# A change to a kernel

A Trainium2 kernel in Tile for eight cores. Each change is traced through the code before it is run; then its result is given, and at the end why.

## The inputs

From the reference program:

~~~python
kernel_name = 'mk_flamingo_gated_d1_seqx_r4_e62d9c'
~~~

The reference program's inputs, by name, type and shape, before any split over the cores:

~~~text
x: bfloat16 [32, 128, 256]
ctx_1024: bfloat16 [32, 128, 256]
g_xattn: bfloat16 [1]
g_ffn: bfloat16 [1]
L0_xattn_Wt: bfloat16 [128, 128]
L0_xattn_Wp: bfloat16 [128, 128]
L0_xattn_Wg: bfloat16 [128, 128]
L0_xattn_Wz: bfloat16 [8, 16, 16]
L0_xattn_gamma: bfloat16 [128]
L0_xattn_beta: bfloat16 [128]
L0_ffn_Wq: bfloat16 [512, 256]
L0_ffn_keys: bfloat16 [4, 128, 2, 64]
L0_ffn_down_embed: bfloat16 [4096, 256]
L0_ffn_up_embed: bfloat16 [4096, 256]
L0_ffn_Wg: bfloat16 [1024, 256]
L0_ffn_Wu: bfloat16 [1024, 256]
L0_ffn_Wd: bfloat16 [256, 1024]
~~~

## The kernel

This version passes the check below.

~~~python
import concourse.bass as bass
from concourse import mybir
BF = mybir.dt.bfloat16
F32 = mybir.dt.float32
U32 = mybir.dt.uint32
U16 = mybir.dt.uint16
ALU = mybir.AluOpType
AF = mybir.ActivationFunctionType
AX = mybir.AxisListType
PSUM = bass.MemoryType.PSUM
P = 128
NB = 4
D = 256
NIX = 32
EPS = 1e-5
def input_shard_spec():
    s = (("core_a", "core_b", "hbm"), None, None)
    return {"x": s, "ctx_1024": s}
def kernel(tc, ins, outs):
    nc = tc.nc
    out = outs[0]
    V, S, T, G = nc.vector, nc.scalar, nc.tensor, nc.gpsimd
    RG = [list(range(8))]
    ET = mybir.EngineType
    with tc.tile_pool(name="const", bufs=1) as cp, tc.tile_pool(name="work", bufs=2) as wp:
        xr = ins["x"].rearrange("b c d -> c b d")
        cr = ins["ctx_1024"].rearrange("b c d -> c b d")
        xt = [cp.tile([P, 2, D], BF, name="xt%d" % i) for i in range(2)]
        ct = [cp.tile([P, 2, D], BF, name="ct%d" % i) for i in range(2)]
        wx = cp.tile([P, 3, P], BF, name="wx")
        wz = cp.tile([P, 16], BF, name="wz")
        gam = cp.tile([P, 4], BF, name="gam")
        nc.sync.dma_start(out=xt[0][:], in_=xr[:, 0:2])
        S.dma_start(out=wz[:], in_=ins["L0_xattn_Wz"].rearrange("g o c -> (g o) c"))
        nc.sync.dma_start(out=ct[0][:], in_=cr[:, 0:2])
        S.dma_start(out=wx[:, 0, :], in_=ins["L0_xattn_Wt"][:, :])
        nc.sync.dma_start(out=wx[:, 1, :], in_=ins["L0_xattn_Wp"][:, :])
        S.dma_start(out=wx[:, 2, :], in_=ins["L0_xattn_Wg"][:, :])
        nc.sync.dma_start(out=xt[1][:], in_=xr[:, 2:4])
        nc.sync.dma_start(out=ct[1][:], in_=cr[:, 2:4])
        keysT = cp.tile([P, 512], BF, name="keysT")
        wq = cp.tile([P, 4, D], BF, name="wq")
        for p in range(2):
            nc.sync.dma_start(
                out=wq[p * 64:(p + 1) * 64],
                in_=ins["L0_ffn_Wq"][p * 256:(p + 1) * 256, :].rearrange("(h n) d -> n h d", h=4),
            )
        nc.sync.dma_start_transpose(out=keysT[:], in_=ins["L0_ffn_keys"].rearrange("h k p n -> (h k) (p n)"))
        dnT = [cp.tile([P, 2, 2048], BF, name="dnT%d" % q) for q in range(2)]
        for q in range(2):
            nc.sync.dma_start_transpose(out=dnT[q][:], in_=ins["L0_ffn_down_embed"][q * 2048:(q + 1) * 2048, :])
        wgfT = cp.tile([P, 2, 1024], BF, name="wgfT")
        wufT = cp.tile([P, 2, 1024], BF, name="wufT")
        nc.sync.dma_start_transpose(out=wgfT[:], in_=ins["L0_ffn_Wg"][:, :])
        nc.sync.dma_start_transpose(out=wufT[:], in_=ins["L0_ffn_Wu"][:, :])
        wdT = cp.tile([P, 8, D], BF, name="wdT")
        nc.sync.dma_start_transpose(out=wdT[:], in_=ins["L0_ffn_Wd"][:, :])
        up = cp.tile([P, NIX, D], BF, name="up")
        nc.sync.dma_start(out=up[:], in_=ins["L0_ffn_up_embed"].rearrange("(a p) d -> p a d", p=P))
        mhalf = cp.tile([P, 8], F32, name="mhalf")
        G.memset(mhalf[:], -0.5)
        ones = cp.tile([P, P], BF, name="ones")
        G.memset(ones[:], 1.0)
        spun = cp.tile([P, 256], BF, name="spun")
        V.memset(spun[:], 0.0)
        warm = cp.tile([P, 2], F32, name="warm")
        S.activation(warm[:, 0:1], mhalf[:, 0:1], AF.Silu)
        ident = cp.tile([P, P], BF, name="ident")
        G.affine_select(out=ident[:], in_=ones[:], pattern=[[-1, P]], compare_op=ALU.is_equal, fill=0.0,
                        base=0, channel_multiplier=1)
        gm = cp.tile([P, 8, 16], BF, name="gm")
        G.affine_select(out=gm[:], in_=ones[:].rearrange("p (a b) -> p a b", b=16), pattern=[[-16, 8], [0, 16]],
                        compare_op=ALU.is_ge, fill=0.0, base=0, channel_multiplier=1)
        G.affine_select(out=gm[:], in_=gm[:], pattern=[[16, 8], [0, 16]],
                        compare_op=ALU.is_ge, fill=0.0, base=15, channel_multiplier=-1)
        for c, n in ((2, "g_xattn"), (3, "g_ffn")):
            G.dma_start(out=gam[:, c:c + 1], in_=ins[n].rearrange("(o c) -> o c", o=1).to_broadcast([P, 1]))
        for c, n in ((0, "gamma"), (1, "beta")):
            G.dma_start(out=gam[:, c:c + 1], in_=ins["L0_xattn_" + n].rearrange("(c o) -> c o", o=1))
        gm16 = cp.tile([P, P], F32, name="gm16")
        gth = cp.tile([P, 2], F32, name="gth")
        tgg = cp.tile([P, 2], F32, name="tgg")
        hnc = [cp.tile([P, D], F32, name="hnc%d" % b) for b in range(NB)]
        hnT = [cp.tile([P, 2, 2 * P], BF, name="hnT%d" % i) for i in range(2)]
        AT = cp.tile([P, 2, 1024], BF, name="AT")
        sil = [cp.tile([P, NIX, 2 * P], BF, name="sil%d" % i) for i in range(2)]
        aT = [cp.tile([P, 8, 2 * P], BF, name="aT%d" % i) for i in range(2)]
        mine = [cp.tile([P, D], BF, name="mine%d" % b) for b in range(3)]
        every = [cp.tile([P, 8, D], BF, name="every%d" % b) for b in range(NB)]
        last_m = [cp.tile([P, P], BF, name="last_m%d" % c) for c in range(2)]
        with tc.tile_pool(name="psm", bufs=3, space=PSUM) as pm:
            pw_cm = tc.tile_pool(name="ps1", bufs=1, space=PSUM)
            ps = pw_cm.__enter__()
            wxT = cp.tile([P, 2, P], BF, name="wxT")
            w2T = cp.tile([P, P], BF, name="w2T")
            def fold_pg():
                ptr = pm.tile([P, 2, P], BF, name="mm")
                for i in range(2):
                    T.transpose(ptr[:, i, :], wx[:, 1 + i, :], ident[:])
                S.activation(wxT[:], ptr[:], AF.Copy)
            wzbT = cp.tile([P, P], BF, name="wzbT")
            def fold_z():
                wzbd = cp.tile([P, 8, 16], BF, name="wzbd")
                V.tensor_tensor(out=wzbd[:], in0=gm[:], in1=wz[:].unsqueeze(1).to_broadcast([P, 8, 16]), op=ALU.mult)
                ptr2 = pm.tile([P, P], BF, name="mm")
                T.transpose(ptr2[:], wzbd[:].rearrange("p a b -> p (a b)"), ident[:])
                S.activation(wzbT[:], ptr2[:], AF.Copy)
            def fold_t():
                pw2 = pm.tile([P, P], F32, name="mm")
                T.matmul(pw2[:], lhsT=wx[:, 0, :], rhs=wzbT[:], start=True, stop=True)
                S.activation(w2T[:], pw2[:], AF.Copy)
            class Pair:
                def __init__(self, hf):
                    self.hf, self.x2, self.c2 = hf, xt[hf], ct[hf]
                def new(self, shape, name, dt=F32):
                    t = cp.tile(shape, dt, name="%s_%d" % (name, self.hf))
                    setattr(self, name, t)
                    return t
                def rsqrt(self, name, var):
                    ve = self.new([P, 2], "ve" + name)
                    V.tensor_scalar(ve[:], var, EPS, None, op0=ALU.add)
                    G.tensor_tensor(out=self.new([P, 2], name)[:], in0=ve[:], in1=mhalf[:, :2], op=ALU.pow)
                def x_stats(self):
                    st, mv = self.new([P, 2, 6], "st"), self.new([P, 2, 2], "mv")
                    for i in range(2):
                        V.bn_stats(st[:, i, :], self.x2[:, i, :])
                    for i in range(2):
                        V.bn_aggr(mv[:, i, :], st[:, i, :])
                    self.rsqrt("rs", mv[:, :, 1])
                def x_shift(self):
                    V.scalar_tensor_tensor(out=self.new([P, 2], "nb")[:], in0=self.mv[:, :, 0], scalar=-1.0, in1=self.rs[:],
                                           op0=ALU.mult, op1=ALU.mult)
                def x_norm(self, i):
                    if i == 0:
                        self.new([P, 2, D], "xn", BF)
                    S.activation(self.xn[:, i, :], self.x2[:, i, :], AF.Identity, bias=self.nb[:, i:i + 1], scale=self.rs[:, i:i + 1])
                def p_mm(self):
                    self.pp = ps.tile([P, 2, D], F32, name="pp")
                    T.matmul(self.pp[:], lhsT=wxT[:, 0, :], rhs=self.xn[:], start=True, stop=True)
                def g_mm0(self):
                    self.pg = ps.tile([P, 2, D], F32, name="pg")
                    T.matmul(self.pg[:], lhsT=wxT[:, 1, :], rhs=self.c2[:], start=True, stop=True)
                def g_mm1(self):
                    S.activation(self.new([P, 2, D], "gsb")[:], self.pg[:], AF.Copy)
                def y_mm(self):
                    self.py = ps.tile([P, 2, D], F32, name="py%d" % self.hf)
                    T.matmul(self.py[:], lhsT=w2T[:], rhs=self.c2[:], start=True, stop=True)
                def zt_(self):
                    zt = self.new([P, 2, D], "z")
                    S.activation(zt[:], self.c2[:], AF.Copy, scale=gth[:, 0:1])
                def z_(self):
                    G.tensor_tensor(out=self.z[:], in0=self.z[:], in1=self.x2[:], op=ALU.add)
                def y_stats(self):
                    sp = self.new([P, 2, 3], "sp")
                    sty, mvy = self.new([P, 2, 6], "sty"), self.new([P, 2, 2], "mvy")
                    for i in range(2):
                        V.bn_stats(sty[:, i, :], self.py[:, i, :])
                    for i in range(2):
                        V.bn_aggr(mvy[:, i, :], sty[:, i, :])
                def y_sums(self):
                    sp, mvy = self.sp, self.mvy
                    V.tensor_copy(sp[:, :, 1], mvy[:, :, 0])
                    V.tensor_tensor(out=sp[:, :, 2], in0=mvy[:, :, 0], in1=mvy[:, :, 0], op=ALU.mult)
                    V.tensor_tensor(out=sp[:, :, 2], in0=sp[:, :, 2], in1=mvy[:, :, 1], op=ALU.add)
                def att(self):
                    sp = self.sp
                    for i in range(2):
                        jk = wp.tile([P, D], BF, name="jk")
                        V.scalar_tensor_tensor(out=jk[:], in0=self.pp[:, i, :], scalar=2.0, in1=self.gsb[:, i, :],
                                               op0=ALU.mult, op1=ALU.mult, accum_out=sp[:, i, 0:1])
                def sums(self):
                    self.pgs = pm.tile([P, 2, 3], F32, name="mm")
                    T.matmul(self.pgs[:], lhsT=gm16[:], rhs=self.sp[:], start=True, stop=True)
                def a_var(self):
                    gs, t1, t2 = self.new([P, 2, 3], "gs"), self.new([P, 2], "t1"), self.new([P, 2], "t2")
                    V.tensor_copy(gs[:], self.pgs[:])
                    V.tensor_tensor(out=t1[:], in0=gs[:, :, 1], in1=gs[:, :, 1], op=ALU.mult)
                    V.tensor_tensor(out=t2[:], in0=gs[:, :, 0], in1=gs[:, :, 0], op=ALU.mult)
                    V.tensor_tensor(out=t1[:], in0=gs[:, :, 2], in1=t1[:], op=ALU.subtract)
                    V.tensor_tensor(out=t2[:], in0=t1[:], in1=t2[:], op=ALU.mult)
                    self.rsqrt("rv", t2[:])
                def h_(self):
                    sc = self.new([P, 2], "sc")
                    V.scalar_tensor_tensor(out=sc[:], in0=self.gs[:, :, 0], scalar=tgg[:, 0:1], in1=self.rv[:], op0=ALU.mult, op1=ALU.mult)
                    sth, mvh = self.new([P, 2, 6], "sth"), self.new([P, 2, 2], "mvh")
                    for i in range(2):
                        b = 2 * self.hf + i
                        V.scalar_tensor_tensor(out=hnc[b][:], in0=self.py[:, i, :], scalar=sc[:, i:i + 1], in1=self.z[:, i, :],
                                               op0=ALU.mult, op1=ALU.add)
                    for i in range(2):
                        V.bn_stats(sth[:, i, :], hnc[2 * self.hf + i][:])
                    for i in range(2):
                        V.bn_aggr(mvh[:, i, :], sth[:, i, :])
                    self.rsqrt("rs2", mvh[:, :, 1])
                    cb = self.new([P, 2], "cb")
                    V.tensor_tensor(out=cb[:], in0=sc[:], in1=self.gs[:, :, 1], op=ALU.mult)
                    V.tensor_scalar(cb[:], cb[:], -1.0, tgg[:, 1:2], op0=ALU.mult, op1=ALU.add)
                def h_norm(self):
                    nb2 = self.new([P, 2], "nb2")
                    V.scalar_tensor_tensor(out=nb2[:], in0=self.mvh[:, :, 0], scalar=-1.0, in1=self.rs2[:], op0=ALU.mult, op1=ALU.mult)
                    hns = []
                    for i in range(2):
                        hn = wp.tile([P, D], BF, name="hn")
                        S.activation(hn[:], hnc[2 * self.hf + i][:], AF.Identity, bias=nb2[:, i:i + 1], scale=self.rs2[:, i:i + 1])
                        hns.append(hn)
                    for i in range(2):
                        hn = hns[i]
                        pt = pm.tile([P, 2, P], BF, name="mm")
                        for k in range(2):
                            T.transpose(pt[:, k, :], hn[:, k * P:(k + 1) * P], ident[:])
                        S.activation(hnT[self.hf][:, :, i * P:(i + 1) * P], pt[:], AF.Copy)
                def h_shift(self):
                    for i in range(2):
                        b = 2 * self.hf + i
                        G.tensor_scalar(hnc[b][:], hnc[b][:], self.cb[:, i:i + 1], None, op0=ALU.add)
            def fold_keys():
                for dc in range(2):
                    for p in range(2):
                        pa = pm.tile([P, 512], F32, name="mm")
                        for h in range(4):
                            T.matmul(pa[:, h * P:(h + 1) * P], lhsT=wq[p * 64:(p + 1) * 64, h, dc * P:(dc + 1) * P],
                                     rhs=keysT[p * 64:(p + 1) * 64, h * P:(h + 1) * P], start=True, stop=True)
                        S.activation(AT[:, dc, p * 512:(p + 1) * 512], pa[:], AF.Copy)
            sims = {}
            def score(b):
                if b == 0:
                    halves = [ps.tile([P, 512], F32, name=n) for n in ("pg", "pp")]
                    keep = [h[:].rearrange("p (h k) -> p h k", k=P) for h in halves]
                else:
                    sim = cp.tile([P, 8, P], F32, name="sim%d" % b)
                    keep = [sim[:, 0:4, :], sim[:, 4:8, :]]
                for hf in range(2):
                    pS = halves[hf] if b == 0 else pm.tile([P, 512], F32, name="mm")
                    for k in range(2):
                        T.matmul(pS[:], lhsT=hnT[b // 2][:, k, (b % 2) * P:(b % 2 + 1) * P],
                                 rhs=AT[:, k, hf * 512:(hf + 1) * 512], start=(k == 0), stop=(k == 1))
                    if b:
                        S.activation(keep[hf], pS[:], AF.Copy)
                sims[b] = keep
            def down(pr, u0, u1):
                for u in range(u0, u1):
                    pw = pm.tile([P, 2, 256], F32, name="mm")
                    for i in range(2):
                        ix = 2 * u + i
                        for k in range(2):
                            T.matmul(pw[:, i], lhsT=dnT[ix // 16][:, k, (ix % 16) * P:(ix % 16 + 1) * P], rhs=hnT[pr][:, k, :],
                                     start=(k == 0), stop=(k == 1))
                    S.activation(sil[pr][:, 2 * u:2 * u + 2, :], pw[:], AF.Silu)
            def mlp(pr, u0, u1):
                for u in range(u0, u1):
                    ev = []
                    for w, f, n in ((wgfT, AF.Silu, "sg"), (wufT, AF.Copy, "su")):
                        pw = pm.tile([P, 2, 256], F32, name="mm")
                        for i in range(2):
                            c = 2 * u + i
                            for k in range(2):
                                T.matmul(pw[:, i], lhsT=w[:, k, c * P:(c + 1) * P], rhs=hnT[pr][:, k, :],
                                         start=(k == 0), stop=(k == 1))
                        e = wp.tile([P, 2, 256], BF, name=n, bufs=4)
                        S.activation(e[:], pw[:], f)
                        ev.append(e)
                    gated.append((pr, u, ev))
            gated = []
            def gate(n, E):
                for pr, u, ev in gated[:n]:
                    E.tensor_tensor(out=aT[pr][:, 2 * u:2 * u + 2, :], in0=ev[0][:], in1=ev[1][:], op=ALU.mult)
                del gated[:n]
            iota = cp.tile([P, P], BF, name="iota")
            iota8 = cp.tile([P, 8, 8, 8], BF, name="iota8")
            st_ = {}
            def pick_a(b):
                sim = sims.pop(b)
                m8 = wp.tile([P, 8, 8], F32, name="m8")
                mi = wp.tile([P, 8, 8], U32, name="mi")
                for i in range(9):
                    if i < 8:
                        V.max(out=m8[:, i, :], in_=sim[i // 4][:, i % 4, :])
                        yield
                    if i > 0:
                        V.max_index(out=mi[:, i - 1, :], in_max=m8[:, i - 1, :], in_values=sim[(i - 1) // 4][:, (i - 1) % 4, :])
                        yield
                cand = wp.tile([P, 4, 8, 8], F32, name="cand")
                V.tensor_tensor(out=cand[:], in0=m8[:, 0:4, :].unsqueeze(3).to_broadcast([P, 4, 8, 8]),
                                in1=m8[:, 4:8, :].unsqueeze(2).to_broadcast([P, 4, 8, 8]), op=ALU.add)
                yield
                mib = wp.tile([P, 8, 8], BF, name="mib")
                V.tensor_copy(mib[:], mi[:])
                yield
                s8 = wp.tile([P, 4, 8], F32, name="s8")
                pk = wp.tile([P, 4, 8], U16, name="pk")
                for h in range(5):
                    if h < 4:
                        V.max(out=s8[:, h, :], in_=cand[:, h].rearrange("p a b -> p (a b)"))
                        yield
                    if h > 0:
                        V.max_index(out=pk[:, h - 1, :], in_max=s8[:, h - 1, :], in_values=cand[:, h - 1].rearrange("p a b -> p (a b)"))
                        yield
                dd = wp.tile([P, 4, 8], F32, name="dd")
                V.tensor_tensor(out=dd[:], in0=s8[:], in1=s8[:, :, 0:1].to_broadcast([P, 4, 8]), op=ALU.subtract)
                yield
                ab = wp.tile([P, 2, 32, 2], U16, name="ab")
                pk2 = pk[:].rearrange("p h k -> p (h k)").unsqueeze(2).to_broadcast([P, 32, 2])
                V.tensor_scalar(ab[:, 0], pk2, 3, None, op0=ALU.logical_shift_right)
                yield
                V.tensor_scalar(ab[:, 1], pk2, 7, None, op0=ALU.bitwise_and)
                yield
                eq = wp.tile([P, 8, 8, 8], BF, name="eq")
                st_[b] = (dd, eq, mib, ab)
                V.tensor_tensor(out=eq[:].rearrange("p s k (a t) -> p (s k) a t", t=2),
                                in0=iota8[:].rearrange("p s k (a t) -> p (s k) a t", t=2),
                                in1=ab[:].rearrange("p s k t -> p (s k) t").unsqueeze(2).to_broadcast([P, 64, 4, 2]), op=ALU.is_equal)
                yield
            def pick_t(b):
                th = wp.tile([P, 4, 8], F32, name="th")
                S.activation(th[:], st_[b][0][:], AF.Tanh, scale=0.5)
                st_[b] += (th,)
            hot = {}
            def pick_b(b):
                dd, eq, mib, ab, th = st_.pop(b)
                V.tensor_tensor(out=eq[:], in0=eq[:], in1=mib[:].unsqueeze(2).to_broadcast([P, 8, 8, 8]), op=ALU.mult)
                yield
                dn = wp.tile([P, 4, 8], F32, name="dn")
                V.tensor_scalar(dn[:], th[:], -1.0, 1.0, op0=ALU.mult, op1=ALU.add)
                yield
                idx = wp.tile([P, 8, 8], BF, name="idx")
                with nc.allow_low_precision("sum of one nonzero small integer"):
                    V.tensor_reduce(out=idx[:], in_=eq[:], axis=AX.X, op=ALU.add)
                yield
                V.reciprocal(dn[:], dn[:])
                yield
                cl = wp.tile([P, 4, 8], BF, name="cl")
                V.tensor_scalar(cl[:], idx[:, 0:4], 31.5, 127.0, op0=ALU.is_ge, op1=ALU.mult)
                yield
                ee = wp.tile([P, 4, 8], F32, name="ee")
                V.scalar_tensor_tensor(out=ee[:], in0=th[:], scalar=1.0, in1=dn[:], op0=ALU.add, op1=ALU.mult)
                yield
                pack = wp.tile([P, 3, 4, 8], BF, name="pack")
                V.tensor_scalar(pack[:, 0], idx[:, 0:4], 31.0, None, op0=ALU.min)
                yield
                zs = wp.tile([P, 4], F32, name="zs")
                V.tensor_reduce(out=zs[:], in_=ee[:], axis=AX.X, op=ALU.add)
                yield
                V.tensor_tensor(out=pack[:, 1], in0=idx[:, 4:8], in1=cl[:], op=ALU.max)
                yield
                V.reciprocal(zs[:], zs[:])
                yield
                V.tensor_tensor(out=pack[:, 2], in0=ee[:], in1=zs[:].unsqueeze(2).to_broadcast([P, 4, 8]), op=ALU.mult)
                yield
                pT = wp.tile([P, 3, 32], BF, name="pT")
                V.transpose(out=pT[:].rearrange("p a b -> p (a b)"), in_=pack[:].rearrange("p a b c -> p (a b c)"))
                yield
                T2 = wp.tile([P, 3, 32, 2], BF, name="T2")
                V.tensor_copy(T2[:], pT[:].unsqueeze(3).to_broadcast([P, 3, 32, 2]))
                yield
                oA = wp.tile([P, 32, 32], BF, name="oA")
                oB = wp.tile([P, 32, P], BF, name="oB")
                hot[b] = (oA, oB)
                def pairs(ap):
                    return ap.rearrange("p g (a t) -> p g a t", t=2)
                def iot(n):
                    return iota[:, 0:n].rearrange("p (a t) -> p a t", t=2).unsqueeze(1).to_broadcast([P, 32, n // 2, 2])
                def row(r, n):
                    return T2[:, r].unsqueeze(2).to_broadcast([P, 32, n // 2, 2])
                V.tensor_tensor(out=pairs(oA[:]), in0=iot(32), in1=row(0, 32), op=ALU.is_equal)
                yield
                E = G if b < 3 else V
                E.tensor_tensor(out=pairs(oA[:]), in0=pairs(oA[:]), in1=row(2, 32), op=ALU.mult)
                V.tensor_tensor(out=pairs(oB[:]), in0=iot(P), in1=row(1, P), op=ALU.is_equal)
                yield
            def steps(gen, n=99):
                for _ in range(n):
                    if next(gen, 0) == 0:
                        return
            def zipped(u, v):
                live = [u, v]
                while live:
                    for g in list(live):
                        if next(g, 0) == 0:
                            live.remove(g)
            def spin(n):
                junk = ps.tile([P, 256], F32, name="junk")
                for _ in range(n):
                    T.matmul(junk[:], lhsT=ident[:], rhs=spun[:], start=True, stop=True)
            H0, H1 = Pair(0), Pair(1)
            with tc.manual_schedule(engines={ET.PE, ET.Activation, ET.DVE, ET.Pool}):
                H0.x_stats()
                spin(8)
                fold_pg()
                fold_z()
                V.tensor_scalar(gm16[:], gm[:].rearrange("p a b -> p (a b)"), 1.0 / 16.0, None, op0=ALU.mult)
                H0.x_shift()
                H1.x_stats()
                H0.g_mm0()
                H0.x_norm(0)
                fold_t()
                spin(2)
                H0.y_mm()
                H0.x_norm(1)
                H0.p_mm()
                H0.y_stats()
                H0.y_sums()
                H0.g_mm1()
                H1.x_shift()
                S.activation(gth[:], gam[:, 2:4], AF.Tanh)
                spin(11)
                H0.att()
                H0.sums()
                H0.zt_()
                H0.z_()
                V.tensor_scalar(tgg[:], gam[:, 0:2], gth[:, 0:1], None, op0=ALU.mult)
                H1.g_mm0()
                H1.y_mm()
                H1.g_mm1()
                spin(6)
                H1.x_norm(0)
                H1.x_norm(1)
                H1.p_mm()
                H0.a_var()
                H1.zt_()
                fold_keys()
                spin(12)
                H1.y_stats()
                H1.z_()
                H0.h_()
                H1.y_sums()
                H1.att()
                H1.sums()
                H0.h_norm()
                H1.a_var()
                score(0)
                score(1)
                a0 = pick_a(0)
                down(0, 0, 4)
                H1.h_()
                steps(a0, 5)
                H1.h_norm()
                G.iota(iota8[:], pattern=[[0, 8], [0, 8], [1, 8]], base=0, channel_multiplier=0, allow_small_or_imprecise_dtypes=True)
                G.iota(iota[:], pattern=[[1, P]], base=0, channel_multiplier=0, allow_small_or_imprecise_dtypes=True)
                H0.h_shift()
                H1.h_shift()
                for e in every:
                    G.tensor_copy(e[:, 0, 0:1], hnc[3][:, 0:1])
                steps(a0)
            pw_cm.__exit__(None, None, None)
            with tc.tile_pool(name="psG", bufs=1, space=PSUM) as pG, tc.tile_pool(name="pso", bufs=1, space=PSUM) as pso, \
                    tc.collective(replica_groups=RG, shared_outs=[e[:] for e in every], sems=5) as cc:
                gXs = {}
                def spread(b, q):
                    oA, oB = hot[b]
                    if q == 0:
                        gXs[b] = wp.tile([P, NIX, P], BF, name="gX")
                    gX = gXs[b]
                    pg4 = pG.tile([P, 4, 16, 32], F32, name="pg4")
                    for g in range(16):
                        for j in range(4):
                            T.matmul(pg4[:, j, g, :], lhsT=oB[32 * j:32 * j + 32, 16 * q + g, :],
                                     rhs=oA[32 * j:32 * j + 32, 16 * q + g, :], start=True, stop=True,
                                     tile_position=(32 * j, 0))
                    for j in range(4):
                        t0 = 32 * j + 16 * q
                        S.activation(gX[:, :, t0:t0 + 16].rearrange("p x g -> p g x"), pg4[:, j], AF.Copy)
                def weigh(b, E, c0=0, c1=4):
                    gX = gXs[b]
                    for c in range(c0, c1):
                        cs = slice(8 * c, 8 * c + 8)
                        E.tensor_tensor(out=gX[:, cs, :], in0=gX[:, cs, :], in1=sil[b // 2][:, cs, (b % 2) * P:(b % 2 + 1) * P],
                                        op=ALU.mult)
                def send(src, dst, sem):
                    inc = cc.remote_dma_broadcast_einops(dst, src, remote_sem=sem, repeat="R p f -> S p R f")
                    cc.wait_inc(sem, inc, acquire=[dst])
                def store(b):
                    nc.sync.dma_start(out=out.rearrange("(r b) c d -> b c r d", r=8)[b], in_=every[b][:])
                pos = {}
                def fin_mm(b, lo, hi):
                    if lo == 0:
                        pos[b] = pm.tile([P, D], F32, name="mm") if b == 2 else pso.tile([P, D], F32, name="po")
                    ts = slice((b % 2) * P, (b % 2 + 1) * P)
                    for n in range(lo, hi):
                        l, r = (aT[b // 2][:, n, ts], wdT[:, n, :]) if n < 8 else (gXs[b][:, n - 8, :], up[:, n - 8, :])
                        T.matmul(pos[b][:], lhsT=l, rhs=r, start=(n == 0), stop=(n == 39))
                def fin_out(b):
                    V.scalar_tensor_tensor(out=mine[b][:], in0=pos[b][:], scalar=gth[:, 1:2], in1=hnc[b][:],
                                           op0=ALU.mult, op1=ALU.add)
                    send(mine[b][:], every[b][:], cc.sems[b])
                    store(b)
                def spread_last(b, q):
                    oA, oB = hot[b]
                    if q == 0:
                        gXs[b] = wp.tile([P, NIX, P], BF, name="gX")
                    gX = gXs[b]
                    xs = slice(16 * q, 16 * q + 16)
                    t0 = (b % 2) * P
                    pg4 = pG.tile([P, 4, 32, 16], F32, name="pg4")
                    for g in range(32):
                        for j in range(4):
                            T.matmul(pg4[:, j, g, :], lhsT=oB[32 * j:32 * j + 32, g, :], rhs=oA[32 * j:32 * j + 32, g, xs],
                                     start=True, stop=True, tile_position=(32 * j, 0))
                    for j in range(2):
                        S.activation(gX[:, xs, 32 * j:32 * j + 32].rearrange("p x g -> p g x"), pg4[:, j], AF.Copy)
                    for j in range(2, 4):
                        V.tensor_tensor(out=gX[:, xs, 32 * j:32 * j + 32].rearrange("p x g -> p g x"), in0=pg4[:, j],
                                        in1=sil[b // 2][:, xs, t0 + 32 * j:t0 + 32 * j + 32].rearrange("p x g -> p g x"), op=ALU.mult)
                    V.tensor_tensor(out=gX[:, xs, 0:64], in0=gX[:, xs, 0:64], in1=sil[b // 2][:, xs, t0:t0 + 64], op=ALU.mult)
                dcs = [slice(c * P, (c + 1) * P) for c in range(2)]
                def fin_last_mlp(b):
                    pos[b] = [pso.tile([P, P], F32, name="po"), pm.tile([P, P], F32, name="mm")]
                    for c in range(2):
                        for i in range(8):
                            T.matmul(pos[b][c][:], lhsT=aT[b // 2][:, i, (b % 2) * P:(b % 2 + 1) * P], rhs=wdT[:, i, dcs[c]],
                                     start=(i == 0), stop=False)
                def fin_last_up(b, x0, x1, c):
                    for ix in range(x0, x1):
                        T.matmul(pos[b][c][:], lhsT=gXs[b][:, ix, :], rhs=up[:, ix, dcs[c]], start=False, stop=(ix == NIX - 1))
                def fin_last_out(b):
                    for c in range(2):
                        V.scalar_tensor_tensor(out=last_m[c][:], in0=pos[b][c][:], scalar=gth[:, 1:2], in1=hnc[b][:, dcs[c]],
                                               op0=ALU.mult, op1=ALU.add)
                        send(last_m[c][:], every[b][:, :, dcs[c]], cc.sems[3 + c])
                    store(b)
                with tc.manual_schedule(engines={ET.PE, ET.Activation, ET.DVE, ET.Pool}):
                    down(0, 4, 8)
                    pick_t(0)
                    down(0, 8, 16)
                    score(2)
                    score(3)
                    zipped(pick_b(0), pick_a(1))
                    mlp(0, 0, 4)
                    gate(4, G)
                    spread(0, 0)
                    down(1, 0, 2)
                    pick_t(1)
                    spread(0, 1)
                    weigh(0, G, 0, 2)
                    down(1, 2, 11)
                    zipped(pick_b(1), pick_a(2))
                    weigh(0, G, 2, 4)
                    spread(1, 0)
                    down(1, 11, 13)
                    spread(1, 1)
                    pick_t(2)
                    weigh(1, G, 0, 2)
                    down(1, 13, 16)
                    mlp(1, 0, 4)
                    fin_mm(0, 0, 40)
                    zipped(pick_b(2), pick_a(3))
                    weigh(1, G, 2, 4)
                    spread(2, 0)
                    spread(2, 1)
                    pick_t(3)
                    weigh(2, G, 2, 4)
                    fin_out(0)
                    fin_mm(1, 0, 40)
                    b3 = pick_b(3)
                    steps(b3, 1)
                    gate(1, V)
                    gate(1, V)
                    steps(b3, 3)
                    gate(1, V)
                    steps(b3, 3)
                    gate(1, V)
                    steps(b3, 3)
                    weigh(2, V, 0, 1)
                    steps(b3, 2)
                    weigh(2, V, 1, 2)
                    steps(b3)
                    fin_mm(2, 0, 20)
                    fin_out(1)
                    spread_last(3, 0)
                    fin_mm(2, 20, 40)
                    fin_last_mlp(3)
                    spread_last(3, 1)
                    fin_out(2)
                    fin_last_up(3, 0, 16, 0)
                    fin_last_up(3, 0, 16, 1)
                    fin_last_up(3, 16, 32, 0)
                    fin_last_up(3, 16, 32, 1)
                    fin_last_out(3)
~~~

## The check

Each version is built for the chip and then run in the instruction-level simulator with its race detector on. The run must end, and the outputs must be finite and agree with the reference within bounds. A version can fail by a data race, a semaphore race, a deadlock, NaN or inf, wrong values, a read of memory that it has not written, or a refusal by the build. The simulator fills memory that was never written with NaN and refuses most reads of bytes that still belong to an earlier tile. Tile gives a tile its slot at its first write; tiles of one tag take their slots in the order in which the code first writes them, while other ready work may be reordered; a deadlock over slots is found when the kernel is built. The race detector takes semaphore waits and drains, with what follows from them, as order. Queue order serves between TensorE's matmuls and transposes, except in the row-tile case below; on another engine it does not order a compute instruction's write after an earlier compute instruction's read, whatever the distance. It also counts as data races, when nothing orders them, two engines on one PSUM bank and 32-partition quadrant, reads included; two matmuls from different row tiles of one tiling mode into one bank and quadrant; and two Pool instructions in which different Q7 cores both read or both write the same 16 partitions, the cores being counted from each operand's start partition. A wait on an engine's compute instruction covers its earlier compute instructions. Most reads of SBUF or PSUM bytes last written under another tensor's name are refused, padding included.

## Change 1, to the kernel above

~~~diff
--- before.py
+++ after.py
@@ -319,28 +319,28 @@
                 dd, eq, mib, ab, th = st_.pop(b)
                 V.tensor_tensor(out=eq[:], in0=eq[:], in1=mib[:].unsqueeze(2).to_broadcast([P, 8, 8, 8]), op=ALU.mult)
                 yield
-                dn = wp.tile([P, 4, 8], F32, name="dn")
-                V.tensor_scalar(dn[:], th[:], -1.0, 1.0, op0=ALU.mult, op1=ALU.add)
-                yield
                 idx = wp.tile([P, 8, 8], BF, name="idx")
                 with nc.allow_low_precision("sum of one nonzero small integer"):
                     V.tensor_reduce(out=idx[:], in_=eq[:], axis=AX.X, op=ALU.add)
                 yield
-                V.reciprocal(dn[:], dn[:])
+                dn = wp.tile([P, 4, 8], F32, name="dn")
+                V.tensor_scalar(dn[:], th[:], -1.0, 1.0, op0=ALU.mult, op1=ALU.add)
                 yield
                 cl = wp.tile([P, 4, 8], BF, name="cl")
                 V.tensor_scalar(cl[:], idx[:, 0:4], 31.5, 127.0, op0=ALU.is_ge, op1=ALU.mult)
                 yield
+                V.reciprocal(dn[:], dn[:])
+                yield
+                pack = wp.tile([P, 3, 4, 8], BF, name="pack")
+                V.tensor_scalar(pack[:, 0], idx[:, 0:4], 31.0, None, op0=ALU.min)
+                yield
                 ee = wp.tile([P, 4, 8], F32, name="ee")
                 V.scalar_tensor_tensor(out=ee[:], in0=th[:], scalar=1.0, in1=dn[:], op0=ALU.add, op1=ALU.mult)
                 yield
-                pack = wp.tile([P, 3, 4, 8], BF, name="pack")
-                V.tensor_scalar(pack[:, 0], idx[:, 0:4], 31.0, None, op0=ALU.min)
+                V.tensor_tensor(out=pack[:, 1], in0=idx[:, 4:8], in1=cl[:], op=ALU.max)
                 yield
                 zs = wp.tile([P, 4], F32, name="zs")
                 V.tensor_reduce(out=zs[:], in_=ee[:], axis=AX.X, op=ALU.add)
-                yield
-                V.tensor_tensor(out=pack[:, 1], in0=idx[:, 4:8], in1=cl[:], op=ALU.max)
                 yield
                 V.reciprocal(zs[:], zs[:])
                 yield
@@ -473,7 +473,7 @@
                 pos = {}
                 def fin_mm(b, lo, hi):
                     if lo == 0:
-                        pos[b] = pm.tile([P, D], F32, name="mm") if b == 2 else pso.tile([P, D], F32, name="po")
+                        pos[b] = pm.tile([P, D], F32, name="mm") if b == 1 else pso.tile([P, D], F32, name="po")
                     ts = slice((b % 2) * P, (b % 2 + 1) * P)
                     for n in range(lo, hi):
                         l, r = (aT[b // 2][:, n, ts], wdT[:, n, :]) if n < 8 else (gXs[b][:, n - 8, :], up[:, n - 8, :])
@@ -486,7 +486,7 @@
                 def spread_last(b, q):
                     oA, oB = hot[b]
                     if q == 0:
-                        gXs[b] = wp.tile([P, NIX, P], BF, name="gX")
+                        gXs[b] = wp.tile([P, 2, NIX, 64], BF, name="gX")
                     gX = gXs[b]
                     xs = slice(16 * q, 16 * q + 16)
                     t0 = (b % 2) * P
@@ -496,21 +496,21 @@
                             T.matmul(pg4[:, j, g, :], lhsT=oB[32 * j:32 * j + 32, g, :], rhs=oA[32 * j:32 * j + 32, g, xs],
                                      start=True, stop=True, tile_position=(32 * j, 0))
                     for j in range(2):
-                        S.activation(gX[:, xs, 32 * j:32 * j + 32].rearrange("p x g -> p g x"), pg4[:, j], AF.Copy)
-                    for j in range(2, 4):
-                        V.tensor_tensor(out=gX[:, xs, 32 * j:32 * j + 32].rearrange("p x g -> p g x"), in0=pg4[:, j],
-                                        in1=sil[b // 2][:, xs, t0 + 32 * j:t0 + 32 * j + 32].rearrange("p x g -> p g x"), op=ALU.mult)
-                    V.tensor_tensor(out=gX[:, xs, 0:64], in0=gX[:, xs, 0:64], in1=sil[b // 2][:, xs, t0:t0 + 64], op=ALU.mult)
+                        S.activation(gX[:, 0, xs, 32 * j:32 * j + 32].rearrange("p x g -> p g x"), pg4[:, j], AF.Copy)
+                    for j in range(2):
+                        V.tensor_tensor(out=gX[:, 1, xs, 32 * j:32 * j + 32].rearrange("p x g -> p g x"), in0=pg4[:, 2 + j],
+                                        in1=sil[b // 2][:, xs, t0 + 64 + 32 * j:t0 + 96 + 32 * j].rearrange("p x g -> p g x"), op=ALU.mult)
+                    V.tensor_tensor(out=gX[:, 0, xs, :], in0=gX[:, 0, xs, :], in1=sil[b // 2][:, xs, t0:t0 + 64], op=ALU.mult)
                 dcs = [slice(c * P, (c + 1) * P) for c in range(2)]
                 def fin_last_mlp(b):
-                    pos[b] = [pso.tile([P, P], F32, name="po"), pm.tile([P, P], F32, name="mm")]
+                    pos[b] = [pm.tile([P, P], F32, name="mm") for _ in range(2)]
                     for c in range(2):
                         for i in range(8):
                             T.matmul(pos[b][c][:], lhsT=aT[b // 2][:, i, (b % 2) * P:(b % 2 + 1) * P], rhs=wdT[:, i, dcs[c]],
                                      start=(i == 0), stop=False)
                 def fin_last_up(b, x0, x1, c):
                     for ix in range(x0, x1):
-                        T.matmul(pos[b][c][:], lhsT=gXs[b][:, ix, :], rhs=up[:, ix, dcs[c]], start=False, stop=(ix == NIX - 1))
+                        T.matmul(pos[b][c][:], lhsT=gXs[b][:, :, ix, :], rhs=up[:, ix, dcs[c]], start=False, stop=(ix == NIX - 1))
                 def fin_last_out(b):
                     for c in range(2):
                         V.scalar_tensor_tensor(out=last_m[c][:], in0=pos[b][c][:], scalar=gth[:, 1:2], in1=hnc[b][:, dcs[c]],
@@ -526,29 +526,29 @@
                     zipped(pick_b(0), pick_a(1))
                     mlp(0, 0, 4)
                     gate(4, G)
+                    pick_t(1)
                     spread(0, 0)
                     down(1, 0, 2)
-                    pick_t(1)
                     spread(0, 1)
                     weigh(0, G, 0, 2)
-                    down(1, 2, 11)
+                    down(1, 2, 10)
                     zipped(pick_b(1), pick_a(2))
                     weigh(0, G, 2, 4)
+                    pick_t(2)
                     spread(1, 0)
-                    down(1, 11, 13)
+                    down(1, 10, 12)
                     spread(1, 1)
-                    pick_t(2)
                     weigh(1, G, 0, 2)
-                    down(1, 13, 16)
+                    down(1, 12, 16)
                     mlp(1, 0, 4)
-                    fin_mm(0, 0, 40)
+                    fin_mm(0, 0, 24)
                     zipped(pick_b(2), pick_a(3))
                     weigh(1, G, 2, 4)
+                    pick_t(3)
                     spread(2, 0)
+                    fin_mm(0, 24, 40)
                     spread(2, 1)
-                    pick_t(3)
                     weigh(2, G, 2, 4)
-                    fin_out(0)
                     fin_mm(1, 0, 40)
                     b3 = pick_b(3)
                     steps(b3, 1)
@@ -559,14 +559,17 @@
                     steps(b3, 3)
                     gate(1, V)
                     steps(b3, 3)
+                    fin_out(0)
+                    steps(b3, 1)
                     weigh(2, V, 0, 1)
+                    steps(b3, 1)
+                    weigh(2, V, 1, 2)
                     steps(b3, 2)
-                    weigh(2, V, 1, 2)
+                    fin_out(1)
                     steps(b3)
-                    fin_mm(2, 0, 20)
-                    fin_out(1)
+                    fin_mm(2, 0, 32)
                     spread_last(3, 0)
-                    fin_mm(2, 20, 40)
+                    fin_mm(2, 32, 40)
                     fin_last_mlp(3)
                     spread_last(3, 1)
                     fin_out(2)
~~~

### Trace

1. Hunks in diff order.
- `pick_b`: reorders DVE instructions on `dn`, `idx`, `cl`, `pack`, `ee`, `zs` (work tags, bufs=2).
- `fin_mm`: `pos[1]` moves to tag `mm` (pool `psm`, 3 slots), `pos[2]` to `po` (1 slot).
- `spread_last`: `gXs[3]` becomes `[P, 2, NIX, 64]` under tag `gX`; its ACT and DVE writes are re-indexed.
- `fin_last_mlp` and `fin_last_up`: the first accumulator moves from `po`, so both are now in `mm`; `lhsT` becomes `gXs[b][:, :, ix, :]`.
- Schedule: `pick_t(1..3)` come earlier, the `down(1, ...)` cuts shift, `fin_mm(0)` is split at 24 around `spread(2, 0)`.
- Tail: `fin_out(0)` and `fin_out(1)` move among the steps of `b3`, which are re-cut; `fin_mm(2)` splits at 32.

2. `pick_b` data flow. The new order is `eq`, `idx`, `dn`, `cl`, reciprocal of `dn`, `pack[:, 0]`, `ee`, `pack[:, 1]`, `zs`, reciprocal of `zs`, `pack[:, 2]`. `ee` reads `dn` after its reciprocal. `pack[:, 1]` reads `cl`, written four instructions earlier. `pack[:, 2]` reads `ee` and `zs`. The transpose reads all three planes afterwards. There are 15 yields before and after. The same-engine dependencies between these DVE instructions need semaphores, and the builder derives these from tile accesses. Nothing reads early.

3. Steps of `b3`: 1+3+3+3 gives 10, then `fin_out(0)`, 11, `weigh(2, V, 0, 1)`, 12, `weigh(2, V, 1, 2)`, 14, `fin_out(1)`, then the rest. Yield 15 follows the `oB` write, so `hot[3]` exists and is complete before `spread_last(3, 0)` in code. No instruction is lost.

4. PSUM slots. `psm` has 3 banks, `pg4` is 4·16·32·4 = 8192 bytes, or 4 banks, and `po` is 1, eight in total. `pos[0]` takes `po`. `pos[2]` needs the same slot: its first write is in `fin_mm(2, 0, 32)`, after `fin_out(0)` has read `pos[0]`. `pos[1]` takes an `mm` slot after the last `mlp(1, 0, 4)` tile; the next `mm` tiles are the two in `fin_last_mlp`. Even if `pos[1]` were still live, 1+2 = 3 fits, and `fin_out(1)` is earlier on DVE. `fin_out(2)` frees `po`, which has no later taker. No slot cycle appears here.

5. Accumulation. The Trainium skill's PSUM page states that a `first_mm` clears bits over the whole bank on the quadrants it writes. While `pos[0]` is open between n=23 and n=24, `spread(2, 0)` writes only `pg4` banks. While `pos[2]` is open between n=31 and n=32, `spread_last(3, 0)` does likewise. The two `pos[3]` tiles sit in separate banks. No partial sum is cleared.

6. The split of `fin_mm(0)`. For n=8..23 the weights are `gX` rows 0..15, covered by `weigh(0, G, 0, 2)`; n=24..39 uses rows 16..31, covered by `weigh(0, G, 2, 4)`. Both are queued on Pool before the PE reads, and the tile dependencies make the PE wait.

7. `gX` has two slots. `spread(2, 0)` makes the third tile, so its first ACT write needs `gX[0]` released, yet `fin_mm(0, 24, 40)` still reads `gX[0]` later in the code. Is that a cycle?
- PE order: the `spread(2, 0)` matmuls into `pg4`, then `fin_mm(0, 24, 40)`, then the `spread(2, 1)` matmuls.
- ACT order: `pick_t(3)`, the `spread(2, 0)` copies, the `spread(2, 1)` copies.
- The first copy waits for the last matmul of `fin_mm(0)`. That matmul needs `po`, already held, and Pool's `weigh(0, G, 2, 4)`, whose data come only from the `spread(0, ...)` copies and `sil[0]`. Neither needs an ACT copy of `spread(2, 0)`.
- The `spread(2, 0)` matmuls need `pg4` free, which the `spread(1, 1)` copies give, and `hot[2]` from `pick_b(2)`.

PE therefore advances past the stalled ACT. A slot is given at the first write, and other engines' ready work may proceed meanwhile, so no cycle closes. A strictly serial allocation over all engines would fail; the stated slot rule does not say that. A small residual doubt stays.

8. `gX[1]` to `gX[3]`: `fin_mm(1, 0, 40)` is ahead of `spread_last(3, 0)` on PE, so the release is plain.

9. Early `pick_t`. `pick_t(1)` follows `zipped(pick_b(0), pick_a(1))`, so `st_[1]` exists; the same holds for 2 and 3. ACT now waits for the tail of `pick_a(b+1)` before copying `spread(b, 0)`. Does that DVE run need those copies?
- `pick_a(3)` reads `sim3` and takes `eq`, `mib`, `dd` slots from b=1, freed by `pick_b(1)` and `pick_t(1)`.
- `pick_b(2)` takes `oA`/`oB` from b=0, freed by the PE matmuls of `spread(0, 1)`, not by `spread(1, ...)` or `spread(2, ...)`.
- `th[3]` replaces `th[1]`, read in `pick_b(1)`.

The stall is finite.

10. `down(1, ...)` cuts: 0–2, 2–10, 10–12, 12–16 cover 0..16 once. `sil[1]` is first read by `weigh(2, ...)`, later. Closed.

11. DVE tail. `fin_out(0)` waits on PE `fin_mm(0, 24, 40)`, which of DVE's work depends only on earlier steps (`pick_b(2)` and before). `fin_out(1)` needs `fin_mm(1)`: `aT[0]` from `gate(4, G)` and rows from `weigh(1, G, 2, 4)` on Pool. `weigh(2, V, 0, 1)` needs the `spread(2, 1)` copies, whose PE work precedes `fin_mm(1)`. `fin_mm(2, 0, 32)` reads rows 0..23: chunks 0 and 1 from DVE, 2 from Pool; n=32..39 reads chunk 3. Sends still run for batches 0, 1, 2, 3 with unchanged semaphores and unchanged `mine[b]` tiles (`last_m[c]` for batch 3), so no wait changes its increments.

12. `spread_last` layout. Size is 2·32·64 = 4096 elements, equal to 32·128. Half 0 receives `pg4[:, 0]` and `pg4[:, 1]` at t=0..63. Half 1 receives `pg4[:, 2 + j]` with `sil` columns t0+64+32j to t0+96+32j: 64..95 and 96..127, as before. The multiply of half 0 uses t0..t0+63. With q=0 and q=1 every byte is written under the new tile before `fin_last_up` reads that row. ACT reads `pg4` banks 0 and 1 and DVE banks 2 and 3, so no bank is shared. DVE has one PSUM input.

13. `lhsT=gXs[b][:, :, ix, :]` is `[P, 2, 64]`, steps 2048 and 1, 128 columns in order t = 64·half + t', matching output partitions. Is it legal? The skill's SBUF page says that later dims are element steps within a partition in a 4-D pattern and that a step must fit 16 bits (32768 fails); 2048 fits. The fast-weight-load step limit of 1,024 concerns steps between columns; whether a two-run weight triggers it the Trainium skill does not say. A builder check demanding a flat weight operand is not shown.

14. No fault was met. The riskiest accesses are the ACT write of `gX[2]` ahead of `fin_mm(0, 24, 40)`, closed by PE reaching those matmuls independently of ACT, and the two-run weight operand, closed by its 128 columns and small step. A build refusal or a build-time slot deadlock are the leftover risks; a pass is forecast.

Verdict before the run: it passes the check (chance of passing: 77 in 100).

### Result

The version was refused by the build.

~~~text
AssertionError: matmul: the stationary operand (lhsT) lowers to [[4096, 128], [2048, 2], [1, 64]], which must be a [K, M] pattern with exactly one free dimension (got 3 dims including the partition dim); slice or rearrange lhsT so its free dims merge (the compiler back end: "RHS AP can only have one free dimension")
~~~

## Trying a fix

The message gives the pattern of a stationary operand: 4096 is the partition row of `[P, 2, NIX, 64]`, 2048 = 32·64 is the step between halves with count 2, and 64 is the run. Only `lhsT=gXs[b][:, :, ix, :]` in `fin_last_up` has this form. Its halves lie 2048 elements apart, so they cannot merge into the one free dimension that the build demands. The change's tile shape and that index set it off; step 13 judged the count and step harmless. A repair must put the 128 columns of one `ix` side by side. Placing the half axis inside `NIX` does so and keeps one matmul for 128 output partitions, without split accumulation. The three `gX` writes and the multiply in `spread_last` must follow. All other printed `lhsT` operands already have one free dimension.

~~~diff
--- before.py
+++ after.py
@@ -487,5 +487,5 @@
                     oA, oB = hot[b]
                     if q == 0:
-                        gXs[b] = wp.tile([P, 2, NIX, 64], BF, name="gX")
+                        gXs[b] = wp.tile([P, NIX, 2, 64], BF, name="gX")
                     gX = gXs[b]
                     xs = slice(16 * q, 16 * q + 16)
@@ -497,9 +497,9 @@
                                      start=True, stop=True, tile_position=(32 * j, 0))
                     for j in range(2):
-                        S.activation(gX[:, 0, xs, 32 * j:32 * j + 32].rearrange("p x g -> p g x"), pg4[:, j], AF.Copy)
+                        S.activation(gX[:, xs, 0, 32 * j:32 * j + 32].rearrange("p x g -> p g x"), pg4[:, j], AF.Copy)
                     for j in range(2):
-                        V.tensor_tensor(out=gX[:, 1, xs, 32 * j:32 * j + 32].rearrange("p x g -> p g x"), in0=pg4[:, 2 + j],
+                        V.tensor_tensor(out=gX[:, xs, 1, 32 * j:32 * j + 32].rearrange("p x g -> p g x"), in0=pg4[:, 2 + j],
                                         in1=sil[b // 2][:, xs, t0 + 64 + 32 * j:t0 + 96 + 32 * j].rearrange("p x g -> p g x"), op=ALU.mult)
-                    V.tensor_tensor(out=gX[:, 0, xs, :], in0=gX[:, 0, xs, :], in1=sil[b // 2][:, xs, t0:t0 + 64], op=ALU.mult)
+                    V.tensor_tensor(out=gX[:, xs, 0, :], in0=gX[:, xs, 0, :], in1=sil[b // 2][:, xs, t0:t0 + 64], op=ALU.mult)
                 dcs = [slice(c * P, (c + 1) * P) for c in range(2)]
                 def fin_last_mlp(b):
@@ -511,5 +511,5 @@
                 def fin_last_up(b, x0, x1, c):
                     for ix in range(x0, x1):
-                        T.matmul(pos[b][c][:], lhsT=gXs[b][:, :, ix, :], rhs=up[:, ix, dcs[c]], start=False, stop=(ix == NIX - 1))
+                        T.matmul(pos[b][c][:], lhsT=gXs[b][:, ix].rearrange("p h t -> p (h t)"), rhs=up[:, ix, dcs[c]], start=False, stop=(ix == NIX - 1))
                 def fin_last_out(b):
                     for c in range(2):
~~~

With `[P, NIX, 2, 64]` the half step is 64, equal to the inner run, so `(h t)` merges into 128 columns of step 1. The tile still holds 4096 elements and its token order is 0 to 127. The refusal came while instructions were being emitted, so it may have hidden a slot deadlock around `gX[2]`, whose slot waits for `fin_mm(0, 24, 40)`. PE reaches those matmuls without the stalled ACT copies, so a pass is likely. Chance of passing: 86 in 100.

The patched version passed the check.

The pass confirms the merged operand, slot order and schedule together; no hunk ran alone, nor did the patched version run on a chip. The patch cures the fault for the check. It gives up the half-major layout: half 0 is no longer one run over `xs`, and each element's offset is the printed kernel's again. "The three `gX` writes and the multiply" miscounts: `spread_last` has two writing lines besides the multiply. "A repair must put the 128 columns of one `ix` side by side" is too strict: the message asks for exactly one free dimension, and columns at any one constant step form one.

## Why change 1 failed

The rule comes from the build's message: a stationary operand must be a [K, M] pattern with exactly one free dimension. Two free dimensions with counts above 1 merge only where the outer step equals the inner count times the inner step. Before the change, `wp.tile([P, NIX, P], BF, name="gX")` with `lhsT=gXs[b][:, ix, :]` took adjacent columns, so nothing had to merge.

On a chip. The build refuses this version, so no program exists and nothing reaches a chip.

The trace in hindsight. Step 13 went wrong. It wrote out the right operand and asked "Is it legal?". It then answered with the general SBUF rule on 4-D patterns and 16-bit steps, which bounds an operand's encoding but does not say that every operand slot takes every shape. Step 14 then called the operand "closed by its 128 columns and small step", with a build refusal as a leftover risk; neither the column count nor a step's being small makes two free dimensions merge.

A comparison with the printed kernel pointed at the risk: its `lhsT` operands, such as `hnT[b // 2][:, k, (b % 2) * P:(b % 2 + 1) * P]` and `w2T[:]`, each have one free dimension. Even `rhs=self.xn[:]`, a three-dimensional tile read whole, has free dimensions that merge. Only the new line gave the weights two dimensions that cannot merge.

Step 12, on the writes of the new layout, holds. The slot deadlock that step 7 left as a small doubt did not appear: the patched version keeps every schedule line of the change, and it was built and passed.

To carry over. When a change re-lays a tile that a matmul reads as `lhsT`, write out the sliced pattern and merge its free dimensions: for a matmul without a DoubleRow `perf_mode`, the build accepts a stationary operand only if exactly one free dimension is left.
